# Splitting the final normalisation and output stores of the last two graphs between ScalarE and VectorE

A Trainium2 kernel in raw Bass, reviewed for correctness before it was run.

## The reference

~~~python
import numpy as np
import jax
import jax.numpy as jnp
def _softmax(x, axis=-1):
    return jax.nn.softmax(x, axis=axis)
def _gelu(x):
    return jax.nn.gelu(x, approximate=True)
def _silu(x):
    return jax.nn.silu(x)
def _sigmoid(x):
    return jax.nn.sigmoid(x)
def _layernorm(x, axis=-1, eps=1e-05):
    m = jnp.mean(x, axis=axis, keepdims=True)
    v = jnp.var(x, axis=axis, keepdims=True)
    return (x - m) / jnp.sqrt(v + eps)
def _scatter_add(tgt, idx, src, axis=0):
    return tgt.at[idx].add(src)
def _segment_sum(src, seg, n):
    return jax.ops.segment_sum(src, seg, n)
kernel_name = 'mk_adj_resnorm_d1_adj_r2_8797a3'
def setup_inputs(seed: int=0):
    np.random.seed(seed)
    _w = jnp.asarray
    def _rec_inputs():
        import jax
        import jax.numpy as jnp
        _gk = jax.random.key(seed)
        x = -0.0002928 + 1 * jax.random.normal(jax.random.fold_in(_gk, 1), (8, 1024, 128), jnp.float32)
        _w = (1.0 + jnp.arange(1024, dtype=jnp.float32)) ** (-0.5)
        _w = _w / _w.mean()
        _pij = jnp.clip(0.0078125 * _w[:, None] * _w[None, :], 0.0, 1.0)
        _a = jax.random.uniform(jax.random.fold_in(_gk, 2), (8, 1024, 1024)) < _pij
        _af = _a.astype(jnp.float32)
        adj = _af
        _nm = jnp.ones((8, 1024), dtype=bool)
        nodemask = jnp.where(_nm, 1.0, 0.0).astype(jnp.float32)
        return (x, adj, nodemask)
    x, adj, nodemask = _rec_inputs()
    def _L0_gnn_setup():
        import jax, jax.numpy as jnp
        import numpy as np
        B, N, C, L = (32, 512, 128, 4)
        def _gru_cell(m, h, w_ih, w_hh, b_ih, b_hh):
            gx = m @ w_ih.T + b_ih
            gh = h @ w_hh.T + b_hh
            xr, xz, xn = jnp.split(gx, 3, axis=-1)
            hr, hz, hn = jnp.split(gh, 3, axis=-1)
            r = jax.nn.sigmoid(xr + hr)
            z = jax.nn.sigmoid(xz + hz)
            n = jnp.tanh(xn + r * hn)
            return (1.0 - z) * n + z * h
        key = jax.random.key(seed)
        ks = jax.random.split(key, 8)
        x = jax.random.normal(ks[0], (B, N, C), dtype=jnp.float32)
        adj = jax.random.randint(ks[1], (B, N, N), 0, 2).astype(jnp.float32)
        mask = jnp.ones((B, N), dtype=jnp.float32)
        s = 1.0 / np.sqrt(C)
        weight = jax.random.uniform(ks[2], (L, C, C), minval=-s, maxval=s, dtype=jnp.float32)
        w_ih = jax.random.uniform(ks[3], (L, 3 * C, C), minval=-s, maxval=s, dtype=jnp.float32)
        w_hh = jax.random.uniform(ks[4], (L, 3 * C, C), minval=-s, maxval=s, dtype=jnp.float32)
        b_ih = jax.random.uniform(ks[5], (L, 3 * C), minval=-s, maxval=s, dtype=jnp.float32)
        b_hh = jax.random.uniform(ks[6], (L, 3 * C), minval=-s, maxval=s, dtype=jnp.float32)
        return {'x': x, 'adj': adj, 'mask': mask, 'weight': weight, 'w_ih': w_ih, 'w_hh': w_hh, 'b_ih': b_ih, 'b_hh': b_hh}
    _L0_gnn_all = _L0_gnn_setup()
    _L0_gnn_in = {k: v for k, v in _L0_gnn_all.items() if k in ('weight', 'w_ih', 'w_hh', 'b_ih', 'b_hh')}
    del _L0_gnn_all
    return {'x': x, 'adj': adj, 'nodemask': nodemask, 'L0_gnn_weight': _L0_gnn_in['weight'], 'L0_gnn_w_ih': _L0_gnn_in['w_ih'], 'L0_gnn_w_hh': _L0_gnn_in['w_hh'], 'L0_gnn_b_ih': _L0_gnn_in['b_ih'], 'L0_gnn_b_hh': _L0_gnn_in['b_hh']}
def reference(x, adj, nodemask, L0_gnn_weight, L0_gnn_w_ih, L0_gnn_w_hh, L0_gnn_b_ih, L0_gnn_b_hh):
    import jax
    import jax.numpy as jnp
    def _L0_gnn_ref(x, adj, mask, weight, w_ih, w_hh, b_ih, b_hh):
        import jax, jax.numpy as jnp
        import numpy as np
        B, N, C, L = (32, 512, 128, 4)
        def _gru_cell(m, h, w_ih, w_hh, b_ih, b_hh):
            gx = m @ w_ih.T + b_ih
            gh = h @ w_hh.T + b_hh
            xr, xz, xn = jnp.split(gx, 3, axis=-1)
            hr, hz, hn = jnp.split(gh, 3, axis=-1)
            r = jax.nn.sigmoid(xr + hr)
            z = jax.nn.sigmoid(xz + hz)
            n = jnp.tanh(xn + r * hn)
            return (1.0 - z) * n + z * h
        h = x
        for i in range(L):
            hw = jnp.einsum('bnc,cd->bnd', h, weight[i])
            m = jnp.einsum('bjn,bjd->bnd', adj, hw)
            h = _gru_cell(m, h, w_ih[i], w_hh[i], b_ih[i], b_hh[i])
        return h * mask[:, :, None]
    x = _layernorm(x + _L0_gnn_ref(x, adj, nodemask, L0_gnn_weight, L0_gnn_w_ih, L0_gnn_w_hh, L0_gnn_b_ih, L0_gnn_b_hh), axis=-1)
    return x
_drawn_inputs = setup_inputs
def setup_inputs(seed=0):
    import zlib
    import numpy as np
    out = dict(_drawn_inputs(seed))
    spreads = {}
    factors = {}
    for name, (base, spread) in spreads.items():
        noise = np.random.default_rng([zlib.crc32(name.encode()), seed]).standard_normal(out[name].shape)
        drawn = base * np.exp(spread * noise) if base else spread * noise
        out[name] = jnp.asarray(drawn.astype(out[name].dtype))
    for name, factor in factors.items():
        out[name] = (out[name] * factor).astype(out[name].dtype)
    return out
~~~

## The kernel before

This version passed the check below.

Parts that the change does not touch are left out, as marked.

~~~python
from contextlib import ExitStack
import concourse.bass as bass
from concourse import mybir
F32 = mybir.dt.float32
F32R = mybir.dt.float32r
I32 = mybir.dt.int32
U16 = mybir.dt.uint16
BF16 = mybir.dt.bfloat16
ALU = mybir.AluOpType
ACT = mybir.ActivationFunctionType
AX = mybir.AxisListType
P = 128
EPS = 1e-5
def gnn_kernel(nc, x, adj, nodemask, weight, w_ih, w_hh, b_ih, b_hh, out):
    B, N, C = x.shape
    L = weight.shape[0]
    NB = N // P
    H = N // 2
    HB = NB // 2
    G = 3
    PAIRS = B // 2
    STEPS = 2 * L
    HS = 2 * STEPS
    HS_IN = HS - 4
    ctx = ExitStack()
    with ctx:
        def sb(name, shape, dt=F32):
            return ctx.enter_context(nc.sbuf_tensor(name, shape, dt))
        def sem(name):
            return ctx.enter_context(nc.semaphore(name))
# ... lines 31 to 49 left out
        act_scratch = sb("act_scratch", [P, 1])
        bias = sb("bias", [P, 2, L * G])
        bsum = sb("bsum", [P, L * G])
        mask = sb("mask", [P, B * NB])
# ... lines 54 to 58 left out
        stats = sb("stats", [P, NB, 6])
        mv = sb("mv", [P, 2, NB, 2])
        vare = sb("vare", [P, 2, NB])
        mhalf = sb("mhalf", [P, NB])
        rstd = sb("rstd", [P, 2, NB])
        shift = sb("shift", [P, 2, NB])
        p_S = [ctx.enter_context(nc.psum_tensor(f"p_S{h}", [P, H], F32)) for h in range(2)]
        p_r = ctx.enter_context(nc.psum_tensor("p_r", [P, H], F32))
        p_z = ctx.enter_context(nc.psum_tensor("p_z", [P, H], F32))
        p_hn = ctx.enter_context(nc.psum_tensor("p_hn", [P, H], F32))
        p_xn = ctx.enter_context(nc.psum_tensor("p_xn", [P, H], F32))
        p_tr = [ctx.enter_context(nc.psum_tensor(f"p_tr{h}", [P, HB, P], F32)) for h in range(2)]
# ... lines 71 to 73 left out
        Q = P // 32
        bounce = nc.dram_tensor("bounce", [2, P, H], F32, kind="Internal").ap()
# ... lines 76 to 103 left out
        y_loaded = [sem(f"y_loaded{s}") for s in range(2)]
        out_stored = [sem(f"out_stored{s}") for s in range(2)]
        xnat_hi = sem("xnat_hi")
        xnat_lo = sem("xnat_lo")
# ... lines 108 to 125 left out
        h_new = sem("h_new")
        h_hi_made = sem("h_hi_made")
        h_split = sem("h_split")
        h_tr = sem("h_tr")
        h_turned = sem("h_turned")
        bounce_out = [sem(f"bounce_out{h}") for h in range(2)]
        bounce_back = [sem(f"bounce_back{h}") for h in range(2)]
        sums_zero = sem("sums_zero")
        nat_hi_made = sem("nat_hi_made")
        nat_split = sem("nat_split")
        y_added = sem("y_added")
        y_stats = sem("y_stats")
        y_aggr = sem("y_aggr")
        var_eps = sem("var_eps")
        rstd_made = sem("rstd_made")
        y_normed = sem("y_normed")
        shift_made = sem("shift_made")
        y0_normed = sem("y0_normed")
        low_red = sem("low_red")
        low_sum = sem("low_sum")
        flag_made = sem("flag_made")
        z_rest = sem("z_rest")
        tr_masked = sem("tr_masked")
        last_added = sem("last_added")
        last_stats = sem("last_stats")
        last_aggr = sem("last_aggr")
        last_var = sem("last_var")
        last_rstd = sem("last_rstd")
        last_normed = sem("last_normed")
        h_kept = sem("h_kept")
        first_new = sem("first_new")
        part_sub = sem("part_sub")
        minus_mean = sem("minus_mean")
        part_mul = sem("part_mul")
        g_loaded = sem("g_loaded")
        g_xtr = sem("g_xtr")
        g_xT = sem("g_xT")
        g_s = sem("g_s")
        g_s_out = sem("g_s_out")
        g_gates = sem("g_gates")
        g_rz = sem("g_rz")
        g_n = sem("g_n")
        g_dve = sem("g_dve")
        g_tr = sem("g_tr")
        g_nat = sem("g_nat")
        g_added = sem("g_added")
        g_stats = sem("g_stats")
        g_aggr = sem("g_aggr")
        g_var = sem("g_var")
        g_rstd = sem("g_rstd")
        g_normed = sem("g_normed")
        CHAIN = 5
        g_S = x_in[:, 1].rearrange("p a b -> p (a b)")
        adj_v = adj.rearrange("b (j p) n -> b j p n", p=P)
        x_v = x.rearrange("b (j p) c -> b p j c", p=P)
        out_v = out.rearrange("b (j p) c -> b p j c", p=P)
        def pairs(eng, body):
            body(0, True, False)
            with eng.Fori(1, PAIRS - 1) as p:
                body(p, False, False)
            body(PAIRS - 1, False, True)
        def general(eng, body, stores=False):
            eng.wait_ge(flag_made, 1)
            inexact = eng.value_load(flag[0:1, 0:1], min_val=0, max_val=1)
            if stores:
                eng.wait_ge(out_stored[0], 16 * PAIRS)
                eng.wait_ge(out_stored[1], 16 * (PAIRS + 1))
            with eng.If(inexact != 0):
                with eng.Fori(0, B) as b:
                    body(b)
                if stores:
                    eng.wait_ge(out_stored[1], 16 * (PAIRS + 1 + B))
        def half(h):
            return slice(h * H, (h + 1) * H)
        def quarter(n):
            return slice(n * H // 2, (n + 1) * H // 2)
        def wait_adj(eng, graph, j, shared=False):
            if not shared:
                eng.wait_ge(adj_ready, NB * graph + j + 1)
            elif j % 2:
                eng.wait_ge(odd_ready, HB * graph + j // 2 + 1)
            else:
                eng.wait_ge(adj_ready, NB * graph + j + 2)
        def by_gate(t):
            return t.rearrange("c (p q) -> c q p", q=G)
        def by_block(t):
            return t.rearrange("c (q p) -> c q p", q=G)
        def column(n):
            return slice(H + quarter(n).start, H + quarter(n).stop)
        QUARTER = slice(0, H // 2)
        last_banks = (p_tr[1], p_S[1][:, :].rearrange("p (i c) -> p i c", c=C))
        LAST_ROWS = slice(HB, NB)
        FORMER_ROWS = slice(0, HB)
        block = ctx.enter_context(nc.Block())
        @block.sync
        def _(sp):
            def load_layer(l):
                sp.dma_start(w_nat[l][:, 0], weight[l]).then_inc(w_in[l], 16)
                sp.dma_start(w_nat[l][:, 1:1 + G], w_ih[l].rearrange("(p q) d -> p q d", p=P)).then_inc(w_in[l], 16)
# ... lines 225 to 258 left out
            def store(p, s):
                sp.wait_ge(y_normed, 2 * p + s + 1)
                sp.dma_start(out_v[2 * p + s], y[:, s]).then_inc(out_stored[s], 16)
            def load_y(p, s, first):
                if not first:
                    sp.wait_ge(out_stored[s], 16 * p)
                sp.dma_start(y[:, s], x_v[2 * p + s]).then_inc(y_loaded[s], 16)
            def send_back(p, g, first):
# ... lines 267 to 282 left out
                                 bounce[h].rearrange("(q r) (m f) -> (r m) q f", q=Q, m=Q)).then_inc(bounce_back[h], 16)
            def body(p, first, last):
                for g in range(STEPS):
                    if g:
                        if not (last and g == STEPS - 1):
                            send_back(p, g - 1, first)
                    elif not first:
                        send_back(p - 1, STEPS - 1, False)
                    if g in (2, 3):
                        next_adj(p, 0, first, last, range((g - 2) * HB, (g - 1) * HB))
                    elif g == 4:
                        if first:
                            sp.wait_ge(start_tr, L)
                        else:
                            store(p - 1, 0)
                    elif g == 5:
                        if not first:
                            store(p - 1, 1)
                        load_y(p, 0, first)
                    elif g == STEPS - 2:
                        load_y(p, 1, first)
                    if last:
                        pass
                    elif g == 5:
                        for s in range(2):
                            sp.wait_ge(xnat_lo, 2 * p + s + 1)
                            sp.dma_start(x_in[:, s], x_v[2 * p + 2 + s]).then_inc(x_loaded[s], 16)
                    elif g == STEPS - 2:
                        next_adj(p, 1, first, False, range(0, 2))
                    elif g == STEPS - 1:
                        next_adj(p, 1, first, False, range(2, NB))
            pairs(sp, body)
            sp.wait_ge(y0_normed, 1)
            sp.dma_start(out_v[B - 2], y[:, 0]).then_inc(out_stored[0], 16)
            sp.wait_ge(last_normed, 1)
            sp.dma_start(out_v[B - 1][:, LAST_ROWS], y[:, 1, LAST_ROWS]).then_inc(out_stored[1], 16)
            sp.wait_ge(last_normed, 2)
            sp.dma_start(out_v[B - 1][:, FORMER_ROWS], y[:, 1, FORMER_ROWS]).then_inc(out_stored[1], 16)
            def graph(b):
                sp.dma_start(adj_in[:, :, :], adj_v[b].rearrange("j p n -> p j n")).then_inc(g_loaded, 16)
                sp.dma_start(x_in[:, 0], x_v[b]).then_inc(g_loaded, 16)
                sp.wait_ge(out_stored[1], 16 * (PAIRS + 1) + 16 * b)
                sp.dma_start(y[:, 0], x_v[b]).then_inc(g_loaded, 16)
                sp.wait_ge(g_normed, b + 1)
                sp.dma_start(out_v[b], y[:, 0]).then_inc(out_stored[1], 16)
            general(sp, graph, stores=True)
        @block.tensor
        def _(pe):
            pe.wait_ge(ident_made, 1)
            def transpose_weights(l):
                px, ph = p_start[l]
                pe.wait_ge(w_in[l], 48)
                if l == 2:
                    pe.wait_ge(start_lo, 1)
                elif l == 3:
                    pe.wait_ge(xT_done, 2)
                for q in range(G):
                    nc.tensor.transpose(px[:, q * C:(q + 1) * C], w_nat[l][:, 1 + q], ident[:, :])
                nc.tensor.transpose(px[:, G * C:(G + 1) * C], w_nat[l][:, 0], ident[:, :])
                for q in range(G):
                    last = nc.tensor.transpose(ph[:, q * C:(q + 1) * C], w_nat[l][:, 1 + G + q], ident[:, :])
                last.then_inc(start_tr, 1)
            def transpose_rows():
                pe.wait_ge(rows_in, 48)
                pe.wait_ge(start_lo, 2)
                nc.tensor.transpose(p_rows[:, 0:2 * L * G], bias_rows[0:2 * L * G],
                                    ident[0:2 * L * G, 0:2 * L * G])
                nc.tensor.transpose(p_rows[:, 2 * L * G:2 * L * G + B * NB], mask_rows[0:B * NB],
                                    ident[0:B * NB, 0:B * NB]).then_inc(rows_tr, 1)
            def join_weights(l):
# ... lines 353 to 366 left out
            TURNED_BEHIND = {1: 0, 3: 1, 4: 2, 5: 3}
            JOINED_BEHIND = {2: 0, 4: 1, 5: 2, 7: 3}
# ... lines 369 to 412 left out
            def product_high(bank, w, l, q, v, start):
                w_h, w_l = w
                cols = slice(q * C, (q + 1) * C)
                nc.tensor.matmul(bank[:, :], w_h[:, l, cols], v[0], start=start, stop=False)
                nc.tensor.matmul(bank[:, :], w_l[:, l, cols], v[0], start=False, stop=False)
# ... lines 418 to 565 left out
        def _(act):
            def copy(dst, src):
                return nc.scalar.activation(dst, src, ACT.Copy)
            act.wait_ge(sums_zero, 1)
            act.wait_ge(ones_made, 1)
            nc.scalar.activation(act_scratch[:, :], ones[:, :], ACT.Sigmoid)
            def split_w_hh(l):
                act.wait_ge(start_tr, l + 1)
                copy(by_gate(wh_hi[:, l]), by_block(p_start[l][1][:, 0:G * C]))
            def split_joined(l):
                act.wait_ge(start_joined, l + 1)
                copy(by_gate(wx_hi[:, l]), by_block(p_start[l][0][:, 0:G * C])).then_inc(start_hi, 1)
            def take_adj(p, s, j, first=False):
                act.wait_ge(adj_loaded[j], 16 * (2 * p + s + 1))
                copy(adj_hi[:, s, j], adj_in[:, j]).then_inc(adj_ready, 2 if first else 1)
            def check_adj(p, s, j, first, wrapped):
                act.wait_ge(adj_loaded[j], 16 * (2 * p + s + 1))
                if not (first and s == 1 and j == 0):
                    act.wait_ge(adj_checked, NB * (2 * p + s - 1) + j)
                column = j if wrapped else NB * (2 * p + s) + j
                nc.scalar.activation(low_words[:, :], adj_in[:, j].bitcast(U16)[:, ::2], ACT.Copy,
                                     accum_out=low_sums[:, bass.ds(column, 1)]).then_inc(adj_checked, 1)
            def split_x(p, s, first):
                act.wait_ge(x_loaded[s], 16 * (p + 1))
                if not first:
                    act.wait_ge(s_done, HS * (p - 1) + 2 * (STEPS - 2 + s) + 2)
                copy(nat_hi[:, s], x_in[:, s]).then_inc(xnat_hi, 1)
            def take_xT(p, s):
                for h in range(2):
                    act.wait_ge(x_tr, 4 * p + 2 * s + h + 1)
                    copy(hT_hi[:, s, half(h)], flat(p_tr[h])).then_inc(xT_hi, 1)
            def take_back(p, g, h):
                act.wait_ge(bounce_back[h], 16 * (STEPS * p + g + 1))
                copy(natural(nat_hi, g % 2, h), back[:, h]).then_inc(nat_hi_made, 1)
            def free_turned(p, g, h, first):
                if not (first and g == 0):
                    act.wait_ge(bounce_out[h], 16 * (STEPS * p + g))
            def gate(dst, bank, done, made, func, b, p, k):
                act.wait_ge(done, HS * p + k + 1)
                nc.scalar.activation(dst, bank, func, bias=b).then_inc(made, 1)
            def s_high(p, g, h):
                act.wait_ge(s_done, HS * p + 2 * g + h + 1)
                copy(S_hi[:, h], p_S[h][:, :]).then_inc(s_hi_made, 1)
            def h_high(p, g, h):
                act.wait_ge(h_new, HS * p + 2 * g + h + 1)
                copy(hT_hi[:, g % 2, half(h)], hT[:, g % 2, half(h)]).then_inc(h_hi_made, 1)
            def scale_blocks(s, blocks):
                for j in blocks:
                    last = nc.scalar.activation(y[:, s, j], y[:, s, j], ACT.Identity, bias=shift[:, s, j:j + 1],
                                                scale=rstd[:, s, j:j + 1])
                return last
            def normalise(p, s, blocks):
                act.wait_ge(shift_made, 2 * p + s + 1)
                last = scale_blocks(s, blocks)
                if blocks.stop == NB:
                    last.then_inc(y_normed, 1)
            def mask_turned():
                act.wait_ge(h_tr, 3)
                for j in range(HB):
                    last = nc.scalar.activation(n_sb[:, 0, j * C:(j + 1) * C], p_tr[0][:, j, :], ACT.Copy,
                                                scale=mask[:, (B - 1) * NB + j:(B - 1) * NB + j + 1])
                last.then_inc(tr_masked, 1)
            def last_step(p):
                g, l = STEPS - 1, L - 1
                k = 2 * g
                b_r, b_z = bsum[:, G * l:G * l + 1], bsum[:, G * l + 1:G * l + 2]
                b_n = bias[:, 0, G * l + 2:G * l + 3]
                s_high(p, g, 0)
                gate(r_sb[:, 0], p_r[:, :], r_done, r_act, ACT.Sigmoid, b_r, p, k)
                gate(z_sb[:, 0], p_z[:, :], z_done, z_act, ACT.Sigmoid, b_z, p, k)
                gate(n_sb[:, 0], t_sb[:, 0], t_add, n_act, ACT.Tanh, b_n, p, k)
                for n in range(2):
                    k += 1
                    cols = quarter(n)
                    act.wait_ge(s_done, HS * p + k + 1)
                    copy(S_hi[:, 1, cols], p_S[1 - n][:, QUARTER]).then_inc(s_hi_made, 1)
                    gate(r_sb[:, 1, cols], p_r[:, QUARTER], r_done, r_act, ACT.Sigmoid, b_r, p, k)
                    gate(z_sb[:, 1, cols], p_z[:, QUARTER], z_done, z_act, ACT.Sigmoid, b_z, p, k)
                    if n == 1:
                        act.wait_ge(t_mul, HS * p + k + 1)
                        act.wait_ge(z_act, HS * p + k + 1)
                        nc.scalar.activation(r_sb[:, 1, cols], z_sb[:, 1, cols], ACT.Copy, bias=1.0,
                                             scale=-1.0).then_inc(z_rest, 1)
                    gate(n_sb[:, 1, cols], t_sb[:, 1, cols], t_add, n_act, ACT.Tanh, b_n, p, k)
                mask_turned()
            def body(p, first, last):
                checks = [(p, 1, j, first, False) for j in range(NB)]
                checks += [(p + 1, 0, j, False, last) for j in range(NB)]
                for g in range(STEPS):
# ... lines 655 to 696 left out
                    if early:
                        act.wait_ge(rows_out, 2)
                    for h in range(2):
                        k = 2 * g + h
# ... lines 701 to 705 left out
                        if early:
                            fill(1 + h)
                        elif h == 1:
                            fill(1)
                        gate(n_sb[:, h], t_sb[:, h], t_add, n_act, ACT.Tanh, bias[:, 0, G * l + 2:G * l + 3], p, k)
                        if h == 0:
                            if 1 <= g <= STEPS - 2:
                                take_back(p, g - 1, 1)
                    if early:
                        fill(3)
                    if l < L - 1:
                        h_high(p, g, 0)
                    if not early:
                        fill(2)
                        fill(3)
                    if g == STEPS - 1 and not last:
                        for j in range(0, 4):
                            take_adj(p + 1, 1, j)
            split_x(0, 0, True)
            take_adj(0, 0, 0, True)
            take_xT(0, 0)
            take_adj(0, 0, 2, True)
            split_w_hh(0)
            split_joined(0)
            take_adj(0, 0, 4, True)
            split_w_hh(1)
            split_joined(1)
            split_w_hh(2)
            take_adj(0, 0, 6, True)
            split_joined(2)
            split_w_hh(3)
            pairs(act, body)
            act.wait_ge(shift_made, B - 1)
            scale_blocks(0, range(NB)).then_inc(y0_normed, 1)
            def graph(b):
                for h in range(2):
                    act.wait_ge(g_xtr, 2 * b + h + 1)
                    copy(hT[:, 0, half(h)], flat(p_tr[h])).then_inc(g_xT, 1)
                for l in range(L):
                    for h in range(2):
                        act.wait_ge(g_s, 2 * L * b + 2 * l + h + 1)
                        copy(g_S[:, half(h)], p_S[h][:, :]).then_inc(g_s_out, 1)
                    for h in range(2):
                        m = 2 * L * b + 2 * l + h
                        act.wait_ge(g_gates, m + 1)
                        nc.scalar.activation(r_sb[:, 0], p_r[:, :], ACT.Sigmoid, bias=bsum[:, G * l:G * l + 1])
                        nc.scalar.activation(z_sb[:, 0], p_z[:, :], ACT.Sigmoid,
                                             bias=bsum[:, G * l + 1:G * l + 2]).then_inc(g_rz, 1)
                        act.wait_ge(g_dve, CHAIN * m + 2)
                        nc.scalar.activation(n_sb[:, 0], t_sb[:, 0], ACT.Tanh,
                                             bias=bias[:, 0, G * l + 2:G * l + 3]).then_inc(g_n, 1)
            general(act, graph)
        @block.vector
        def _(dve):
            def lo(dst, src, hi):
                return nc.vector.tensor_tensor(dst, src, hi.bitcast(F32), ALU.subtract)
            nc.vector.memset(ones[:, :], 1.0).then_inc(ones_made, 1)
            nc.vector.memset(low_sums[:, :], 0.0).then_inc(sums_zero, 1)
            def copy_weights(l):
                dve.wait_ge(start_tr, l + 1)
                nc.vector.tensor_copy(w_tr[:, l], p_start[l][0][:, 0:(1 + G) * C]).then_inc(start_copied, 1)
            def split_weights(l):
                dve.wait_ge(start_hi, l + 1)
                lo(by_gate(wh_lo[:, l]), by_block(p_start[l][1][:, 0:G * C]), by_gate(wh_hi[:, l]))
                lo(by_gate(wx_lo[:, l]), by_block(p_start[l][0][:, 0:G * C]), by_gate(wx_hi[:, l])).then_inc(start_lo, 1)
            def split_x(p, s):
                dve.wait_ge(xnat_hi, 2 * p + s + 1)
# ... lines 773 to 780 left out
            def take_rows():
                dve.wait_ge(rows_tr, 1)
                nc.vector.tensor_copy(bias[:, :, :].rearrange("p a b -> p (a b)"), p_rows[:, 0:2 * L * G])
                nc.vector.tensor_copy(mask[:, :], p_rows[:, 2 * L * G:2 * L * G + B * NB]).then_inc(rows_out, 1)
            def turn(p, g, h):
# ... lines 786 to 791 left out
            def residual(p, s, h):
# ... lines 793 to 795 left out
                for i in range(HB):
# ... lines 797 to 799 left out
                    last = nc.vector.scalar_tensor_tensor(after, back[:, h, :, i], mask[:, bass.ds(col, 1)], after,
                                                          ALU.mult, ALU.add)
                last.then_inc(y_added, 1)
            def measure(p, s, h):
# ... lines 804 to 810 left out
            def moments(s, h):
                for j in range(h * HB, (h + 1) * HB):
                    last = nc.vector.bn_aggr(mv[:, s, j], stats[:, j])
                if h == 1:
                    last.then_inc(y_aggr, 1)
            def variance_eps(p, s):
                dve.wait_ge(y_aggr, 2 * p + s + 1)
                nc.vector.tensor_scalar(vare[:, s], mv[:, s, :, 1], EPS, None, ALU.add).then_inc(var_eps, 1)
            def graph_moments(p, s):
                for h in range(2):
                    moments(s, h)
                variance_eps(p, s)
            def make_shift(p, s):
                dve.wait_ge(rstd_made, 2 * p + s + 1)
                nc.vector.scalar_tensor_tensor(shift[:, s], mv[:, s, :, 0], -1.0, rstd[:, s], ALU.mult,
                                               ALU.mult).then_inc(shift_made, 1)
            def s_low(p, g, h):
                dve.wait_ge(s_hi_made, HS * p + 2 * g + h + 1)
# ... lines 829 to 838 left out
            def gated(p, k, h, cols):
                dve.wait_ge(hn_done, HS * p + k + 1)
                dve.wait_ge(r_act, HS * p + k + 1)
                nc.vector.scalar_tensor_tensor(t_sb[:, h, cols], p_hn[:, 0:cols.stop - cols.start],
                                               bias[:, 1, G * L - 1:G * L], r_sb[:, h, cols],
                                               ALU.add, ALU.mult).then_inc(t_mul, 1)
            def candidate(p, k, h, cols):
                dve.wait_ge(xn_done, HS * p + k + 1)
# ... lines 847 to 849 left out
            def add_masked(y_rows, bank, column, count):
                for i in range(count):
                    last = nc.vector.scalar_tensor_tensor(y_rows[:, i], bank[:, i, :], mask[:, column + i:column + i + 1],
                                                          y_rows[:, i], ALU.mult, ALU.add)
                last.then_inc(y_added, 1)
            def residual_transposed(p, h):
# ... lines 856 to 859 left out
            def last_residual(p, n):
                if n == 0:
                    dve.wait_ge(y_loaded[1], 16 * PAIRS)
                dve.wait_ge(h_tr, 4 + n)
                j = HB + n * (HB // 2)
# ... lines 865 to 870 left out
            def last_moments(rows, made):
                for j in range(rows.start, rows.stop):
                    last = nc.vector.bn_aggr(mv[:, 1, j], stats[:, j])
                last.then_inc(last_aggr, 1)
                dve.wait_ge(last_aggr, made)
                nc.vector.tensor_scalar(vare[:, 1, rows], mv[:, 1, rows, 1], EPS, None, ALU.add).then_inc(last_var, 1)
            def last_normal(rows, made):
                dve.wait_ge(last_rstd, made)
                for j in range(rows.start, rows.stop):
                    last = nc.vector.tensor_scalar(y[:, 1, j], y[:, 1, j], mv[:, 1, j, 0:1], rstd[:, 1, j:j + 1],
                                                   ALU.subtract, ALU.mult)
                last.then_inc(last_normed, 1)
            def s_low_quarter(p, n):
                dve.wait_ge(s_hi_made, HS * p + 2 * STEPS - 1 + n + 1)
                lo(S_lo[:, 1, quarter(n)], p_S[1 - n][:, QUARTER], S_hi[:, 1, quarter(n)]).then_inc(s_split, 1)
            def last_step(p):
                g = STEPS - 1
                k = 2 * g
                whole = slice(0, H)
                s_low(p, g, 0)
                new_state(p, g - 1, 1)
# ... lines 892 to 905 left out
                dve.wait_ge(part_sub, 1)
                nc.vector.tensor_tensor(t_sb[:, 1, cols], z_sb[:, 1, cols], t_sb[:, 1, cols],
                                        ALU.mult).then_inc(part_mul, 1)
                dve.wait_ge(part_mul, 1)
                nc.vector.tensor_tensor(former, n_sb[:, 1, cols], t_sb[:, 1, cols], ALU.add).then_inc(h_new, 1)
                k += 1
                gated(p, k, 1, quarter(1))
                candidate(p, k, 1, quarter(1))
                former, cols = hT[:, 1, column(1)], quarter(1)
                wait_stats(p, 0, 1)
                moments(0, 0)
                moments(0, 1)
                variance_eps(p, 0)
                nc.vector.tensor_scalar(shift[:, 0], mv[:, 0, :, 0], -1.0, None, ALU.mult).then_inc(minus_mean, 1)
                dve.wait_ge(n_act, HS * p + k + 1)
                dve.wait_ge(z_rest, 1)
                nc.vector.tensor_tensor(n_sb[:, 1, cols], r_sb[:, 1, cols], n_sb[:, 1, cols],
                                        ALU.mult).then_inc(part_mul, 1)
                dve.wait_ge(part_mul, 2)
                dve.wait_ge(h_kept, 1)
                nc.vector.tensor_tensor(former, n_sb[:, 1, cols], t_sb[:, 0, QUARTER], ALU.add).then_inc(h_new, 1)
                last_residual(p, 0)
                last_measure(p, 0)
                last_residual(p, 1)
                last_measure(p, 1)
                dve.wait_ge(last_stats, 2)
                last_moments(LAST_ROWS, 1)
                dve.wait_ge(last_added, 1)
                for j in range(HB):
                    last = nc.vector.bn_stats(stats[:, j], y[:, 1, j])
                last.then_inc(last_stats, 1)
                dve.wait_ge(last_stats, 3)
                last_moments(FORMER_ROWS, 2)
                last_normal(LAST_ROWS, 1)
                last_normal(FORMER_ROWS, 2)
            def body(p, first, last):
                for g in range(STEPS):
                    l, s = divmod(g, 2)
                    if last and g == STEPS - 1:
                        last_step(p)
                        break
                    ended = (p, 0) if g == STEPS - 1 else (p - 1, 1) if g == 0 and not first else None
                    if g:
                        new_state(p, g - 1, 1)
                    elif not first:
                        new_state(p - 1, STEPS - 1, 1)
                    if l == 0 and not (first and g == 0):
                        take_xT(p, s)
                    if g:
                        turn(p, g - 1, 1)
                    elif not first:
                        turn(p - 1, STEPS - 1, 1)
                    s_low(p, g, 0)
                    if 1 <= g <= STEPS - 2:
                        h_low(p, g - 1, 1)
                    if first and g == 0:
                        s_low(p, g, 1)
                        split_weights(L - 1)
                    if g == 0 and not first:
                        measure(p - 1, 0, 0)
                    if g == 0:
                        split_x(p, 1)
                    elif g == STEPS - 1 and not last:
                        split_x(p + 1, 0)
                    if not (first and g == 0):
                        s_low(p, g, 1)
                    if not first:
                        if g == 1:
# ... lines 974 to 976 left out
                    for h in range(2):
                        k = 2 * g + h
                        dve.wait_ge(hn_done, HS * p + k + 1)
                        dve.wait_ge(r_act, HS * p + k + 1)
                        nc.vector.scalar_tensor_tensor(t_sb[:, h], p_hn[:, :], bias[:, 1, G * l + 2:G * l + 3],
                                                       r_sb[:, h], ALU.add, ALU.mult).then_inc(t_mul, 1)
                        dve.wait_ge(xn_done, HS * p + k + 1)
                        dve.wait_ge(t_mul, HS * p + k + 1)
# ... lines 985 to 989 left out
                        if h == 0:
# ... lines 991 to 994 left out
                            if last and g == STEPS - 2:
                                dve.wait_ge(low_sum, 1)
                                nc.vector.tensor_scalar(flag[0:1, :], p_S[0][0:1, 0:1], 0.0, None,
                                                        ALU.is_gt).then_inc(flag_made, 1)
                            if first and g == 0:
# ... lines 1000 to 1032 left out
            dve.wait_ge(rows_out, 1)
            nc.vector.tensor_tensor(bsum[:, :], bias[:, 0], bias[:, 1], ALU.add).then_inc(rows_out, 1)
            pairs(dve, body)
            def graph(b):
                for l in range(L):
                    for h in range(2):
                        m = 2 * L * b + 2 * l + h
                        n, t, z = n_sb[:, 0], t_sb[:, 0], z_sb[:, 0]
                        dve.wait_ge(g_rz, m + 1)
                        nc.vector.scalar_tensor_tensor(t, p_hn[:, :], bias[:, 1, G * l + 2:G * l + 3],
                                                       r_sb[:, 0], ALU.add, ALU.mult).then_inc(g_dve, 1)
                        dve.wait_ge(g_dve, CHAIN * m + 1)
                        nc.vector.tensor_tensor(t, p_xn[:, :], t, ALU.add).then_inc(g_dve, 1)
                        dve.wait_ge(g_n, m + 1)
                        nc.vector.tensor_tensor(t, hT[:, 0, half(h)], n, ALU.subtract).then_inc(g_dve, 1)
                        dve.wait_ge(g_dve, CHAIN * m + 3)
                        nc.vector.tensor_tensor(t, z, t, ALU.mult).then_inc(g_dve, 1)
                        dve.wait_ge(g_dve, CHAIN * m + 4)
                        nc.vector.tensor_tensor(hT[:, 0, half(h)], n, t, ALU.add).then_inc(g_dve, 1)
# ... lines 1052 to 1071 left out
                dve.wait_ge(g_aggr, b + 1)
                nc.vector.tensor_scalar(vare[:, 0], mv[:, 0, :, 1], EPS, None, ALU.add).then_inc(g_var, 1)
                dve.wait_ge(g_rstd, b + 1)
                for j in range(NB):
# ... lines 1076 to 1080 left out
        def _(pool):
# ... lines 1082 to 1086 left out
            def inverse_deviation(p, s):
                pool.wait_ge(var_eps, 2 * p + s + 1)
                nc.gpsimd.tensor_tensor(rstd[:, s], vare[:, s], mhalf[:, :], ALU.pow).then_inc(rstd_made, 1)
            def body(p, first, last):
                for g in range(STEPS):
# ... lines 1092 to 1097 left out
                    for h in range(1 if last and g == STEPS - 1 else 2):
# ... lines 1099 to 1105 left out
                        nc.gpsimd.tensor_tensor(t_sb[:, h], z_sb[:, h], t_sb[:, h],
                                                ALU.mult).then_inc(d_mul, 1)
                        if last and g == STEPS - 1:
                            pool.wait_ge(d_mul, HS * p + k + 1)
# ... lines 1110 to 1114 left out
            pool.wait_ge(first_new, 1)
            pool.wait_ge(z_act, HS * PAIRS + 1)
            nc.gpsimd.tensor_tensor(t_sb[:, 0, QUARTER], z_sb[:, 1, quarter(1)], hT[:, 1, column(1)],
                                    ALU.mult).then_inc(h_kept, 1)
            inverse_deviation(PAIRS - 1, 0)
            pool.wait_ge(minus_mean, 1)
            pool.wait_ge(rstd_made, B - 1)
            nc.gpsimd.tensor_tensor(shift[:, 0], shift[:, 0], rstd[:, 0], ALU.mult).then_inc(shift_made, 1)
            pool.wait_ge(tr_masked, 1)
            pool.wait_ge(y_loaded[1], 16 * PAIRS)
            nc.gpsimd.tensor_tensor(y[:, 1, FORMER_ROWS], y[:, 1, FORMER_ROWS],
                                    n_sb[:, 0].rearrange("p (j c) -> p j c", c=C), ALU.add).then_inc(last_added, 1)
            for n, rows in enumerate((LAST_ROWS, FORMER_ROWS)):
                pool.wait_ge(last_var, n + 1)
                nc.gpsimd.tensor_tensor(rstd[:, 1, rows], vare[:, 1, rows], mhalf[:, 0:HB],
                                        ALU.pow).then_inc(last_rstd, 1)
            def graph(b):
                pool.wait_ge(g_var, b + 1)
                nc.gpsimd.tensor_tensor(rstd[:, 0], vare[:, 0], mhalf[:, :], ALU.pow).then_inc(g_rstd, 1)
            general(pool, graph)
_INS = ['x', 'adj', 'nodemask', 'L0_gnn_weight', 'L0_gnn_w_ih', 'L0_gnn_w_hh', 'L0_gnn_b_ih', 'L0_gnn_b_hh']
def kernel(**inputs):
# ... lines 1137 to 1142 left out
    for name in _INS:
        a = _np.ascontiguousarray(inputs[name])
        arrays[f"in_{name}_dram"] = a
        args.append(nc.dram_tensor(f"in_{name}_dram", a.shape, _mybir.dt.from_np(a.dtype), kind="ExternalInput").ap())
    out = nc.dram_tensor("out_0_dram", inputs["x"].shape, _mybir.dt.float32, kind="ExternalOutput").ap()
# ... lines 1148 to 1151 left out
~~~

## The change

The tail after the last pair is shortened. Graph B-2 is normalised on ScalarE in two halves, so its first half can be stored while the second is still being scaled. For graph B-1, ScalarE takes block 0 of the former rows off VectorE: it adds the negated mean, then multiplies by the reciprocal deviation. VectorE normalises the other seven blocks meanwhile, and the semaphore counts are adjusted to match.

~~~diff
--- before.py
+++ after.py
@@ -155,8 +155,9 @@
         h_kept = sem("h_kept")
         first_new = sem("first_new")
         part_sub = sem("part_sub")
         minus_mean = sem("minus_mean")
+        centred = sem("centred")
         part_mul = sem("part_mul")
         g_loaded = sem("g_loaded")
         g_xtr = sem("g_xtr")
         g_xT = sem("g_xT")
@@ -187,9 +188,9 @@
         def general(eng, body, stores=False):
             eng.wait_ge(flag_made, 1)
             inexact = eng.value_load(flag[0:1, 0:1], min_val=0, max_val=1)
             if stores:
-                eng.wait_ge(out_stored[0], 16 * PAIRS)
+                eng.wait_ge(out_stored[0], 16 * (PAIRS + 1))
                 eng.wait_ge(out_stored[1], 16 * (PAIRS + 1))
             with eng.If(inexact != 0):
                 with eng.Fori(0, B) as b:
                     body(b)
@@ -312,12 +313,14 @@
                     elif g == STEPS - 1:
                         next_adj(p, 1, first, False, range(2, NB))
             pairs(sp, body)
             sp.wait_ge(y0_normed, 1)
-            sp.dma_start(out_v[B - 2], y[:, 0]).then_inc(out_stored[0], 16)
+            sp.dma_start(out_v[B - 2][:, FORMER_ROWS], y[:, 0, FORMER_ROWS]).then_inc(out_stored[0], 16)
+            sp.wait_ge(y0_normed, 2)
+            sp.dma_start(out_v[B - 2][:, LAST_ROWS], y[:, 0, LAST_ROWS]).then_inc(out_stored[0], 16)
             sp.wait_ge(last_normed, 1)
             sp.dma_start(out_v[B - 1][:, LAST_ROWS], y[:, 1, LAST_ROWS]).then_inc(out_stored[1], 16)
-            sp.wait_ge(last_normed, 2)
+            sp.wait_ge(last_normed, 3)
             sp.dma_start(out_v[B - 1][:, FORMER_ROWS], y[:, 1, FORMER_ROWS]).then_inc(out_stored[1], 16)
             def graph(b):
                 sp.dma_start(adj_in[:, :, :], adj_v[b].rearrange("j p n -> p j n")).then_inc(g_loaded, 16)
                 sp.dma_start(x_in[:, 0], x_v[b]).then_inc(g_loaded, 16)
@@ -735,9 +738,15 @@
             split_joined(2)
             split_w_hh(3)
             pairs(act, body)
             act.wait_ge(shift_made, B - 1)
-            scale_blocks(0, range(NB)).then_inc(y0_normed, 1)
+            scale_blocks(0, range(HB)).then_inc(y0_normed, 1)
+            scale_blocks(0, range(HB, NB)).then_inc(y0_normed, 1)
+            act.wait_ge(minus_mean, 2)
+            nc.scalar.activation(y[:, 1, 0], y[:, 1, 0], ACT.Identity, bias=shift[:, 1, 0:1]).then_inc(centred, 1)
+            act.wait_ge(centred, 1)
+            act.wait_ge(last_rstd, 2)
+            nc.scalar.activation(y[:, 1, 0], y[:, 1, 0], ACT.Copy, scale=rstd[:, 1, 0:1]).then_inc(last_normed, 1)
             def graph(b):
                 for h in range(2):
                     act.wait_ge(g_xtr, 2 * b + h + 1)
                     copy(hT[:, 0, half(h)], flat(p_tr[h])).then_inc(g_xT, 1)
@@ -935,10 +944,11 @@
                     last = nc.vector.bn_stats(stats[:, j], y[:, 1, j])
                 last.then_inc(last_stats, 1)
                 dve.wait_ge(last_stats, 3)
                 last_moments(FORMER_ROWS, 2)
+                nc.vector.tensor_scalar(shift[:, 1, 0:1], mv[:, 1, 0, 0:1], -1.0, None, ALU.mult).then_inc(minus_mean, 1)
                 last_normal(LAST_ROWS, 1)
-                last_normal(FORMER_ROWS, 2)
+                last_normal(slice(1, HB), 2)
             def body(p, first, last):
                 for g in range(STEPS):
                     l, s = divmod(g, 2)
                     if last and g == STEPS - 1:
~~~

## The check

The check is the build for the chip, then a run in the instruction-level simulator with its race detector on. The run must end, and the outputs must be finite and agree with the reference within bounds. The ways it can end:

A. it passes
B. a data race: two accesses to the same memory (SBUF, PSUM or DRAM) that nothing orders, a PSUM bank conflict among them
C. a semaphore race: a wait that different increments can meet, or an increment or clear that is not ordered with a wait and can change what the wait sees
D. deadlock or hang: instructions wait on each other for ever, whether the build finds the cycle, the simulator stops, or the run times out
E. NaN or inf turns up in an output or on the way
F. wrong values: finite, but they differ from the reference by more than the check allows
G. a read of memory that was never written or still holds another tile's data, or an access out of bounds
H. the build refuses the kernel: no space, an operand or instruction that the hardware rules do not allow, or a check of the builder such as low-precision accumulation
I. the chip stops the program with an error

## The review, before the run

The sizes are B = 8, PAIRS = 4, NB = 8, HB = 4. FORMER_ROWS is blocks 0–3 and LAST_ROWS is blocks 4–7.

**`out_stored` counts.** On slot 0, `store(p - 1, 0)` runs three times and the tail now adds two stores. That makes 5 × 16 = `16 * (PAIRS + 1)`, as `general` now expects. Slot 1 keeps 3 + 2. Both waits are for the full total, so two DMAs in flight on one semaphore do no harm. The waits in `load_y` stop at 16·3, before the tail. Safe.

**`y0_normed`.** Both increments come from ScalarE in program order, after blocks 0–3 and after blocks 4–7. The sync queue waits for 1 and stores FORMER_ROWS, then waits for 2 and stores LAST_ROWS. Safe.

**`minus_mean`.** Both increments are VectorE's, in order. Pool waits for 1 (`shift[:, 0]`) and ScalarE waits for 2 (`shift[:, 1, 0:1]`). Safe.

**Inputs of the ScalarE block.**
- `mv[:, 1, 0, 0:1]` is read after the `last_aggr` wait inside `last_moments(FORMER_ROWS, 2)`.
- `y[:, 1, 0]` was written by Pool (`last_added`) and read by `bn_stats`. VectorE waited for both before it raised `minus_mean` to 2.
- The in-place pair on ScalarE is separated by `act.wait_ge(centred, 1)`. `rstd` is covered by `last_rstd` at 2.
- VectorE now runs `slice(1, HB)`, so no block of `y` is written by both engines.
- The older ScalarE read of `shift[:, 1]` precedes, in queue order, gate outputs on which VectorE has since waited.

**Deadlock.** ScalarE finishes `mask_turned` before its new waits. Pool therefore gets `tr_masked` and VectorE gets `last_added`. No cycle.

**Operands and numerics.** Identity with a pointer bias and Copy with a pointer scale are both already used in this kernel. (y − mean)·rstd is the same formula as before.

**`last_normed`, the least trusted place.** It used to have one producer: VectorE raised it to 1 after LAST_ROWS and to 2 after FORMER_ROWS. Now it has three increments from two engines:
- VectorE after blocks 4–7, in `last_normal(LAST_ROWS, 1)`;
- VectorE after blocks 1–3, in `last_normal(slice(1, HB), 2)`;
- ScalarE after block 0, in `...scale=rstd[:, 1, 0:1]).then_inc(last_normed, 1)`.

The wait for 3 needs all three and is sound. The intermediate wait is not:
`sp.wait_ge(last_normed, 1)` followed by `sp.dma_start(out_v[B - 1][:, LAST_ROWS], y[:, 1, LAST_ROWS])`.

ScalarE's increment depends on `minus_mean` at 2, `centred` and `last_rstd` at 2. VectorE raises `minus_mean` and `last_var` before it starts `last_normal(LAST_ROWS, 1)`. Nothing makes ScalarE wait for that call, so either engine can raise `last_normed` to 1.

The timing does not hide this. After `last_var` reaches 2, VectorE still has the small shift op and four 128-column `tensor_scalar` ops. At roughly 150 fixed cycles plus 64 each, the four take about 0.9 µs. ScalarE needs Pool's [128, 4] `pow` and one activation. By the Trainium skill's page "ScalarE: Activation LUTs" that activation costs about 186 + 93 + 107 ≈ 390 ns. The centring activation can overlap the `pow`. ScalarE can plausibly arrive first, and the store would then read blocks 4–7 while VectorE is still rewriting them.

The root is a threshold of 1 that two unordered increments can meet. The data race on `y[:, 1, LAST_ROWS]` is its consequence. Elsewhere one semaphore serves two engines only when the increments are chained: `shift_made` goes from VectorE to Pool through `var_eps` and `minus_mean`. A separate semaphore for ScalarE's block, with the former-rows store waiting on both, would close it.

Chances: A 6%, B 8%, C 82%, D 1%, E 0.5%, F 1%, G 0.5%, H 0.5%, I 0.5%.

Forecast: C

## The result

The version failed with a semaphore race.

~~~text
SemaphoreRace: SP (I-734) waits for semaphore $182 last_normed >= 1, which can be met by DVE (I-6077) (incremented it to 1) and also by Activation (I-4702) (incremented it to 3): on hardware the wait may pass after either.
~~~

## The repair

A later version passed the same check. Against the failing version:

~~~diff
--- before.py
+++ after.py
@@ -151,18 +151,19 @@
         last_aggr = sem("last_aggr")
         last_var = sem("last_var")
         last_rstd = sem("last_rstd")
         last_normed = sem("last_normed")
         h_kept = sem("h_kept")
         first_new = sem("first_new")
         part_sub = sem("part_sub")
         minus_mean = sem("minus_mean")
         centred = sem("centred")
+        row_normed = sem("row_normed")
         part_mul = sem("part_mul")
         g_loaded = sem("g_loaded")
         g_xtr = sem("g_xtr")
         g_xT = sem("g_xT")
         g_s = sem("g_s")
         g_s_out = sem("g_s_out")
         g_gates = sem("g_gates")
         g_rz = sem("g_rz")
         g_n = sem("g_n")
@@ -313,19 +314,20 @@
                     elif g == STEPS - 1:
                         next_adj(p, 1, first, False, range(2, NB))
             pairs(sp, body)
             sp.wait_ge(y0_normed, 1)
             sp.dma_start(out_v[B - 2][:, FORMER_ROWS], y[:, 0, FORMER_ROWS]).then_inc(out_stored[0], 16)
             sp.wait_ge(y0_normed, 2)
             sp.dma_start(out_v[B - 2][:, LAST_ROWS], y[:, 0, LAST_ROWS]).then_inc(out_stored[0], 16)
             sp.wait_ge(last_normed, 1)
             sp.dma_start(out_v[B - 1][:, LAST_ROWS], y[:, 1, LAST_ROWS]).then_inc(out_stored[1], 16)
-            sp.wait_ge(last_normed, 3)
+            sp.wait_ge(last_normed, 2)
+            sp.wait_ge(row_normed, 1)
             sp.dma_start(out_v[B - 1][:, FORMER_ROWS], y[:, 1, FORMER_ROWS]).then_inc(out_stored[1], 16)
             def graph(b):
                 sp.dma_start(adj_in[:, :, :], adj_v[b].rearrange("j p n -> p j n")).then_inc(g_loaded, 16)
                 sp.dma_start(x_in[:, 0], x_v[b]).then_inc(g_loaded, 16)
                 sp.wait_ge(out_stored[1], 16 * (PAIRS + 1) + 16 * b)
                 sp.dma_start(y[:, 0], x_v[b]).then_inc(g_loaded, 16)
                 sp.wait_ge(g_normed, b + 1)
                 sp.dma_start(out_v[b], y[:, 0]).then_inc(out_stored[1], 16)
             general(sp, graph, stores=True)
@@ -739,19 +741,19 @@
             split_w_hh(3)
             pairs(act, body)
             act.wait_ge(shift_made, B - 1)
             scale_blocks(0, range(HB)).then_inc(y0_normed, 1)
             scale_blocks(0, range(HB, NB)).then_inc(y0_normed, 1)
             act.wait_ge(minus_mean, 2)
             nc.scalar.activation(y[:, 1, 0], y[:, 1, 0], ACT.Identity, bias=shift[:, 1, 0:1]).then_inc(centred, 1)
             act.wait_ge(centred, 1)
             act.wait_ge(last_rstd, 2)
-            nc.scalar.activation(y[:, 1, 0], y[:, 1, 0], ACT.Copy, scale=rstd[:, 1, 0:1]).then_inc(last_normed, 1)
+            nc.scalar.activation(y[:, 1, 0], y[:, 1, 0], ACT.Copy, scale=rstd[:, 1, 0:1]).then_inc(row_normed, 1)
             def graph(b):
                 for h in range(2):
                     act.wait_ge(g_xtr, 2 * b + h + 1)
                     copy(hT[:, 0, half(h)], flat(p_tr[h])).then_inc(g_xT, 1)
                 for l in range(L):
                     for h in range(2):
                         act.wait_ge(g_s, 2 * L * b + 2 * l + h + 1)
                         copy(g_S[:, half(h)], p_S[h][:, :]).then_inc(g_s_out, 1)
                     for h in range(2):
~~~

## Which parts matter

Each of these was run through the same check:

- only the part of the repair at lines 160 to 160 (from `part_mul = sem("part_mul")`) of the failing version: failed with a semaphore race, as before
- the repair without its part at lines 322 to 322 (from `sp.wait_ge(last_normed, 3)`) of the failing version: deadlocked ("DeadlockException: Deadlock detected! / simulate(): machine quiescent with 5 timeline(s) still parked — deadlock: /   core 0 I-6707: parked on SemWait { wait: SyncWait { sync_type: semaphore, id: 97, ant_name: Some("barrier_Pool_Activation_PE_DVE_SP_release"), wait_mode: sem_ge_imm, wait_value: Some(1), wait_reg: None }, receive_overhead_ns: 4 }")
- the repair without its part at lines 748 to 748 (from `nc.scalar.activation(y[:, 1, 0], y[:, 1, 0], ACT.Copy, scale=rstd[:, 1`) of the failing version: failed with a semaphore race, as before

## Why

The fault is the reuse of `last_normed` for a second producer. Before the change only VectorE incremented it, in program order: to 1 after LAST_ROWS, to 2 after FORMER_ROWS. The change adds an increment on ScalarE, `...scale=rstd[:, 1, 0:1]).then_inc(last_normed, 1)`. The final wait was raised to `sp.wait_ge(last_normed, 3)`, but the intermediate wait stayed at `sp.wait_ge(last_normed, 1)`.

A wait for the full total is met only when all three increments have arrived, so the wait for 3 is sound. A wait for 1 is met by whichever increment comes first. It guards the store of `y[:, 1, LAST_ROWS]`, which needs VectorE's `last_normal(LAST_ROWS, 1)` in particular.

Nothing puts ScalarE's increment behind that call. ScalarE waits for `minus_mean` at 2, `centred` at 1 and `last_rstd` at 2. VectorE's own part in these comes before `last_normal(LAST_ROWS, 1)` in its program; the rest is done by Pool and by ScalarE itself. `last_moments(FORMER_ROWS, 2)` raises `last_var` to 2, on which Pool makes the second `rstd`, and the `shift[:, 1, 0:1]` operation raises `minus_mean` to 2. From there the two engines run freely.

The message states this. In the simulated run VectorE brought `last_normed` to 1 and ScalarE brought it to 3, and the checker adds that on hardware the wait may pass after either. The simulated order was therefore the intended one. The check objected to the missing ordering, not to an order that occurred.

The repair cures the fault. Three lines work together with the declaration `row_normed = sem("row_normed")`:
- ScalarE's block now ends in `.then_inc(row_normed, 1)`. `last_normed` has one producer again, and its value 1 can only mean that LAST_ROWS are done.
- `sp.wait_ge(last_normed, 2)` matches the two increments that remain.
- `sp.wait_ge(row_normed, 1)` keeps the former-rows store behind ScalarE's block 0.

The partial runs agree:
- The declaration alone left the race as before.
- The repair without ScalarE's moved increment also failed with the race. By the code, that version also has a wait on `row_normed` that nothing meets, but the race is what the check reported.
- The repair without the change at the final wait deadlocked. On the sync queue `sp.wait_ge(last_normed, 3)` stands before the former-rows store, while VectorE's two increments are all that exist. The count stops at 2 and the sync queue stays there. The tool line names only an instruction parked on a barrier semaphore, so tracing it to this wait is a reading of the code.

No run tried the repair without the new `row_normed` wait alone. By the code, the former-rows store would then lack any order against ScalarE's block 0 (not run).

The split of graph B-2 into two stores, the raised `out_stored[0]` count, the second use of `minus_mean` and the centring step stand unchanged in the version that passed. None of them needed repair.

The evidence does not settle whether the checker would also have reported a data race on `y`, or how often ScalarE would come first on a chip.

## On a chip

It could do harm: if ScalarE's increment arrived first, the store of blocks 4–7 of graph B-1 could send rows that VectorE had not yet normalised. This rests on the code and on the Trainium skill's page "Trainium Architecture — The Big Picture", which says that the engines run in parallel and synchronise only through semaphores. No chip run is shown, and in the simulated run VectorE came first.

## The review in hindsight

The review forecast C and named the place. The deciding step was to list the producers of `last_normed`, see that it "used to have one producer", and test each threshold separately: 3 needs every increment, while 1 can be met by either engine. It then confirmed from the code that nothing makes ScalarE wait for `last_normal(LAST_ROWS, 1)`. It also proposed the repair that later passed, a separate semaphore with the former-rows store waiting on both.

One flaw is in the timing. "The timing does not hide this" and "ScalarE can plausibly arrive first" rest on VectorE's shift operation and four normalising operations set against Pool's `pow`, which is given no time, and one activation, without a full timeline for ScalarE. In the simulated run ScalarE came last and brought the count to 3. The forecast did not need the estimate, because the missing ordering alone was enough for the check.

## What to carry to other kernels

When part of a job moves to another engine, do not let that engine increment a semaphore that already has intermediate waits, unless its increment is ordered against the old producer's. A wait for the full total stays sound with several unordered producers; a lower threshold can be met by the wrong one, and the check reports it even when the simulated order is the intended one. Give the new producer its own semaphore, make the consumer wait on both, and recount every threshold on the old one: a final wait left at the old total deadlocked here.
